# A change to a kernel

A Trainium2 kernel in raw Bass. Each change is traced through the code before it is run; then its result is given, and at the end why.

## The inputs

From the reference program:

~~~python
kernel_name = 'mk_audio_tower_d1_tok_audfeat1024_r4_a05583'
~~~

The reference program's inputs, by name, type and shape:

~~~text
x: float32 [64, 125, 128]
L0_tok_W: float32 [256, 256]
L0_tok_b: float32 [256]
L0_tok_gamma: float32 [256]
L0_tok_beta: float32 [256]
L0_attn_Wq: float32 [256, 256]
L0_attn_Wk: float32 [256, 256]
L0_attn_Wv: float32 [256, 256]
L0_attn_Wo: float32 [256, 256]
L0_ffn_router_w: float32 [256, 4]
L0_ffn_router_b: float32 [4]
L0_ffn_w1: float32 [4, 256, 1024]
L0_ffn_w3: float32 [4, 256, 1024]
L0_ffn_w2: float32 [4, 1024, 256]
~~~

## The kernel

This version passes the check below. Parts that the changes do not touch are left out, as marked.

~~~python
from contextlib import ExitStack
import concourse.bass as bass
from concourse import mybir
F32 = mybir.dt.float32
F32R = mybir.dt.float32r
I32 = mybir.dt.int32
U32 = mybir.dt.uint32
ALU = mybir.AluOpType
ACT = mybir.ActivationFunctionType
AX = mybir.AxisListType
CLIPS, SEQ, HEADS, HD = 64, 64, 16, 16
DM = HEADS * HD
TOKENS = CLIPS * SEQ
TILE = 128
PAIRS = TOKENS // (2 * TILE)
EXPERTS, FF = 4, 1024
KC = DM // 128
# ... lines 18 to 25 left out
C = {}
# ... lines 27 to 30 left out
    C[_name] = (_at, _at + _width)
# ... lines 32 to 59 left out
def wait(eng, sem, value):
    if not isinstance(value, int) or value > 0:
        eng.wait_ge(sem, value)
# ... lines 63 to 74 left out
class Shared:
    def __init__(self, nc, ctx):
        def sb(name, shape, dt=F32):
            return ctx.enter_context(nc.sbuf_tensor(name, shape, dt))
# ... lines 79 to 98 left out
def attention_phase(nc, patches, w_tok, vecs, w_qkv, w_o, w_r, consts, w13, w2, out, rows, shared):
    with ExitStack() as ctx:
        def sb(name, shape, dt=F32):
            return ctx.enter_context(nc.sbuf_tensor(name, shape, dt))
        def sem(name):
            return ctx.enter_context(nc.semaphore(name))
# ... lines 105 to 111 stand in the diff
        def k(name):
            return K[:, C[name][0]:C[name][1]]
        pt = sb("pt", [128, 2, KC, 128])
# ... lines 115 to 121 left out
        mv2 = sb("mv2", [128, 2, 2])
        sd2 = sb("sd2", [128, 2])
        rs2 = sb("rs2", [128, 2])
# ... lines 125 to 148 stand in the diff
        sd3 = sb("sd3", [128, 2])
        rs3 = sb("rs3", [128, 2])
        xrow = [sb(f"xrow{s}", [128, 2, ROW]) for s in range(2)]
        xnT = sb("xnT", [128, 2, KC, 128])
# ... lines 153 to 156 left out
        rk = sb("rk", [128, 2, 4])
        mask = [sb(f"mask{s}", [128, 2, 4]) for s in range(2)]
# ... lines 159 to 191 left out
        tabf = sb("tabf", [128, 2 * BLOCKS])
        padrow = sb("padrow", [1, EXPERTS], I32)
        chosen = shared.chosen
# ... lines 195 to 206 stand in the diff
        S["scat_hi"], S["scat_lo"] = shared.scat_hi, shared.scat_lo
        block = ctx.enter_context(nc.Block())
        @block.sync
        def _(sp):
            for dst, src, ready in ((K[:, :], consts, "embed_in"), (wtok[:, :, :], w_tok, "embed_in"),
                                    (vec[:, :, :], vecs[:, 0:3 * DM].rearrange("p (a n) -> p a n", a=3), "embed_in"),
                                    (rbias[:, :], vecs[:, 3 * DM:3 * DM + 4], "const_in"), (wqkv[:, :, :], w_qkv, "const_in"),
                                    (wo[:, :, :], w_o, "const_in"), (wr[:, :, :], w_r, "const_in")):
                if ready == "const_in" and src is w_qkv:
                    sp.dma_start(pt[:, :, :, :], patches[0]).then_inc(S["pt_in"], 16)
                sp.dma_start(dst, src).then_inc(S[ready], 16)
            def write_padding():
                sp.wait_ge(S["pad_ready"], 1)
                sp.wait_ge(S["padrow_ready"], 1)
                for e in range(EXPERTS):
                    end = sp.value_load(padrow[0:1, e:e + 1], min_val=e * REGION, max_val=e * REGION + TOKENS - 2 * TILE)
                    for at, tiles in ((0, 4), (BLOCK, 2)):
# ... lines 224 to 227 left out
            def step(i, par, front, att, back, route):
# ... lines 229 to 233 left out
                if back:
                    wait(sp, S["x2_ready"], i)
                    sp.dma_start(out[bass.ds((i - 1) * 256, 256), :].rearrange("(u p) n -> p u n", p=128),
                                 x2[:, :, :]).then_inc(S["out_stored"], 16)
                if att:
                    wait(sp, S["h_ready"], i + 1)
                    sp.dma_start(held[:, :, :], h[par][:, :, :]).then_inc(S["held_in"], 16)
# ... lines 241 to 245 left out
            sp.wait_ge(S["out_stored"], 16 * PAIRS)
        @block.tensor
        def _(pe):
            pe.wait_ge(S["embed_in"], 16 * 3)
            def distances(a, u):
                if u == 1:
                    wait(pe, S["dist_ready"], 4 * a + 2)
                for j in range(8):
                    mm = pe.matmul(DB[j // 4][:, (j % 4) * 128:(j % 4 + 1) * 128], tk[:, u, j, :],
                                   tq[:, u, j, :, :].rearrange("p g q -> p (g q)"), start=True, stop=True)
                mm.then_inc(S["d_done"], 1)
# ... lines 257 to 273 stand in the diff
                    wait(pe, S["pt_in"], 16 * (f + 1))
                    wait(pe, S["tka_ready"], 2 * f - 1)
                    for u in range(2):
                        for c in range(KC):
                            mm = pe.matmul(M0[:, u * DM:(u + 1) * DM], pt[:, u, c, :], wtok[:, c, :],
                                           start=(c == 0), stop=(c == KC - 1))
                    mm.then_inc(S["e_done"], 1)
                if att or back:
                    wait(pe, S["tka_ready"], 2 * (i + 1) if att else 2 * PAIRS)
                    wait(pe, S["tkb_ready"], 2 * (i + 1) if att else 2 * PAIRS)
                if back:
                    wait(pe, S["v_ready"], 4 * i)
# ... lines 286 to 293 stand in the diff
                                           v[1 - par][:, u, j, :, :, :].rearrange("p a b c -> p (a b c)"),
                                           start=True, stop=True)
                        mm.then_inc(S["av_done"], 1)
# ... lines 297 to 304 stand in the diff
                    wait(pe, S["an_ready"], 8 * i)
                    for u in range(2):
                        for c in range(2):
                            mm = pe.transpose(M1[:, (2 * u + c) * 128:(2 * u + c + 1) * 128],
                                              an[:, u, c, :, :].rearrange("p a b -> p (a b)"), k("ident"))
                    mm.then_inc(S["at_done"], 1)
                if att:
# ... lines 312 to 321 stand in the diff
                if front:
                    wait(pe, S["hn_ready"], 2 * f + 2)
                    for u in range(2):
                        for c in range(KC):
                            mm = pe.transpose(M3[:, (2 * u + c) * 128:(2 * u + c + 1) * 128],
                                              hn[:, u, c * 128:(c + 1) * 128], k("ident"))
                    mm.then_inc(S["ht_done"], 1)
                if att:
                    densities(a, 1, 1)
                    densities(a, 1, 0)
                if front:
# ... lines 333 to 342 stand in the diff
                        wait(pe, S["den_ready"], 4 * a + 4)
                    for u in range(2):
                        for c in range(KC):
                            mm = pe.transpose(P1[:, (2 * u + c) * 128:(2 * u + c + 1) * 128],
# ... lines 347 to 353 stand in the diff
                        for c in range(KC):
                            mm = pe.matmul(P1[:, u * 4:u * 4 + 4], xnT[:, u, c, :], wr[:, c, :],
                                           start=(c == 0), stop=(c == KC - 1))
# ... lines 357 to 363 stand in the diff
                        for m in range(8):
                            mm = pe.transpose(PS[:, 2 * u + m // 4, (m % 4) * 128:(m % 4 + 1) * 128],
                                              aug[:, u, 1, 2 * m:2 * m + 2, :, :].rearrange("p a b c -> p (a b c)"),
                                              k("ident"))
                        mm.then_inc(S["tk_done"], 1)
                        if att:
                            wait(pe, S["dist_ready"], 4 * a + 3 + u)
                        for m in range(8):
                            mm = pe.matmul(DB[u][:, m * 64:(m + 1) * 64],
                                           aug[:, u, 0, 2 * m:2 * m + 2, :, :].rearrange("p a b c -> p (a b c)"),
                                           k("fold"), start=True, stop=True)
# ... lines 375 to 387 stand in the diff
                    pe.matmul(P1[:, 24:32], k("ones"), msk, start=True, stop=True).then_inc(S["px_done"], 1)
            walk(pe, step)
        @block.vector
        def _(dve):
            dve.memset(aug[:, :, :, :, :, :], 0.0).then_inc(S["zero_ready"], 1)
# ... lines 393 to 400 stand in the diff
                    dve.memset(aug[own, u, 0, :, c, HD + 1:HD + 2], 1.0)
                    dve.memset(aug[own, u, 1, :, c, HD:HD + 1], 1.0)
                    for s in range(2):
                        last = dve.memset(v[s][own, u, :, c, :, HD:VW], 1.0)
                last.then_inc(S["init_ready"], 1)
            dve.wait_ge(S["embed_in"], 16 * 3)
            dve.tensor_copy(base[:, :], k("region")).then_inc(S["init_ready"], 1)
            dve.tensor_copy(tokno[:, :], k("number")).then_inc(S["init_ready"], 1)
            def stats(src, st, mv, p, n1, n2, ready, upto):
                dve.wait_ge(ready, upto)
                for u in range(2):
                    last = dve.bn_stats(st[:, u, :], src(u)).then_inc(S[n1], 1)
                wait_apart(dve, S["passed_dve"], S[n1], 2 * p + 2)
                for u in range(2):
                    last = dve.bn_aggr(mv[:, u, :], st[:, u, :]).then_inc(S[n2], 1)
            def inverse(sd, rs, p, n1, n2):
                dve.wait_ge(S[n1], p + 1)
                dve.reciprocal(rs[:, :], sd[:, :]).then_inc(S[n2], 1)
                dve.wait_ge(S[n2], p + 1)
            def densities(a, u):
                for half in (1, 0):
                    dve.wait_ge(S["p_done"], 4 * a + 2 * u + 2 - half)
# ... lines 423 to 430 left out
            def probabilities(a, u):
                dve.wait_ge(S["e_ready"], 2 * a + u + 1)
                if u == 0:
                    wait(dve, S["av_done"], 2 * a)
                dve.tensor_tensor(prob[:, u, :], dist[:, u, :], den[:, u, :], ALU.mult).then_inc(S["w_ready"], 1)
            def normalise(b, u):
                dve.wait_ge(S["av_done"], 2 * b + u + 1)
                for g in range(2):
                    own = slice(64 * g, 64 * g + 64)
                    den_ps = PS[own, 1 + 2 * u:3 + 2 * u, 0:16 * VW].rearrange(
                        "p k (j c d e) -> p k j c d e", j=4, c=2, d=2)[:, :, :, :, g, HD]
                    dve.reciprocal(rden[own, u, :, :, :], den_ps).then_inc(S["rden_ready"], 1)
                if u == 0:
                    wait(dve, S["at_done"], b)
                for g in range(2):
                    own = slice(64 * g, 64 * g + 64)
                    dve.wait_ge(S["rden_ready"], 4 * b + 2 * u + g + 1)
                    for q in range(2):
                        o_ps = PS[own, 1 + 2 * u + q, 0:16 * VW].rearrange(
                            "p (j c d e) -> p j c d e", j=4, c=2, d=2)[:, :, :, g, 0:HD]
                        dst = an[own, u, :, 4 * q:4 * q + 4, :].rearrange("p c j e -> p j c e")
                        dve.tensor_tensor(dst, o_ps, rden[own, u, q, :, :].unsqueeze(3).to_broadcast([64, 4, 2, HD]),
                                          ALU.mult).then_inc(S["an_ready"], 1)
            def gates(c, par):
                g0 = 5 * c
                dve.wait_ge(S["ex_ready"], c + 1)
                dve.tensor_tensor(mg[:, :, :], ex[:, :, :], mask[par][:, :, :], ALU.mult).then_inc(S["gate_step"], 1)
# ... lines 458 to 462 left out
                dve.tensor_tensor(xrow[par][:, :, DM:DM + 4], mg[:, :, :],
                                  r2[:, :].unsqueeze(2).to_broadcast([128, 2, 4]), ALU.mult).then_inc(S["gate_step"], 1)
                dve.tensor_copy(xrow[par][:, :, DM + 4:DM + 5], tokno[:, :].unsqueeze(2)).then_inc(S["gate_step"], 1)
# ... lines 466 to 468 left out
            def step(i, par, front, att, back, route):
                f, a, b = i + 1, i, i - 1
                if front:
                    dve.wait_ge(S["e_done"], f + 1)
                    wait(dve, S["yn_ready"], 2 * f)
                    dve.tensor_tensor(y[:, :, :], M0[:, :].rearrange("p (u n) -> p u n", u=2),
                                      vec[:, 0:1, :].to_broadcast([128, 2, DM]), ALU.add).then_inc(S["y_ready"], 1)
                    stats(lambda u: y[:, u, :], st1, mv1, f, "st1_ready", "mv1_ready", S["y_ready"], f + 1)
                if isinstance(i, int) and i < 0:
# ... lines 478 to 483 stand in the diff
                if front:
                    inverse(sd1, rs1, f, "sd1_ready", "rs1_ready")
                    wait(dve, S["yg_ready"], f)
# ... lines 487 to 492 stand in the diff
                    stats(lambda u: h[1 - par][:, u, :], st2, mv2, f, "st2_ready", "mv2_ready", S["h_ready"], f + 1)
                if att:
                    densities(a, 0)
                if front:
                    inverse(sd2, rs2, f, "sd2_ready", "rs2_ready")
                    wait(dve, S["ht_done"], f)
                    for u in range(2):
                        dve.tensor_scalar(hn[:, u, :], h[1 - par][:, u, :], mv2[:, u, 0:1], rs2[:, u:u + 1],
                                          ALU.subtract, ALU.mult).then_inc(S["hn_ready"], 1)
                if back:
                    dve.wait_ge(S["wo_done"], i)
                    wait(dve, S["out_stored"], 16 * (i - 1))
                    dve.wait_ge(S["held_in"], 16 * i)
# ... lines 506 to 511 stand in the diff
                    inverse(sd3, rs3, b, "sd3_ready", "rs3_ready")
                    wait(dve, S["scat_hi"], 32 * (i - 2))
                    wait(dve, S["scat_lo"], 32 * (i - 2))
                    for u in range(2):
                        dve.tensor_scalar(xrow[1 - par][:, u, 0:DM], x2[:, u, :], mv3[:, u, 0:1], rs3[:, u:u + 1],
                                          ALU.subtract, ALU.mult).then_inc(S["xn_ready"], 1)
                if att:
                    densities(a, 1)
                    add_density(a, 1)
                if front:
                    for u in range(2):
                        dve.wait_ge(S["v_done"], 2 * f + u + 1)
                        for c in range(2):
                            own = slice(64 * c, 64 * c + 64)
                            dve.tensor_copy(v[1 - par][own, u, :, c, :, 0:HD],
                                            PS[own, 2 * u + 1, 0:DM].rearrange("p (j g e) -> p j g e", j=8, g=2))\
                               .then_inc(S["v_ready"], 1)
                        dve.wait_ge(S["sq_ready"], 2 * f + u + 1)
                        if u == 0:
                            wait(dve, S["xy_done"], f)
                        dve.tensor_reduce(nrm[:, u, :, :].rearrange("p a b -> p (a b)"),
                                          sq[:, u, :].rearrange("p (a e) -> p a e", e=HD), AX.X, ALU.add)\
                           .then_inc(S["nrm_ready"], 1)
                        dve.wait_ge(S["nrm_ready"], 2 * f + u + 1)
                        dve.tensor_scalar(nrm[:, u, 0, :], nrm[:, u, 0, :], 0.25, None, ALU.mult).then_inc(S["nq_ready"], 1)
                        dve.wait_ge(S["nq_ready"], 2 * f + u + 1)
                        nq = nrm[:, u, 0, :].unsqueeze(2).to_broadcast([128, HEADS, 2])
                        nk = nrm[:, u, 1, :].unsqueeze(2).to_broadcast([128, HEADS, 2])
                        clip = k("clip").unsqueeze(1).to_broadcast([128, HEADS, 2])
# ... lines 541 to 550 stand in the diff
                                      rbias[:, :].unsqueeze(1).to_broadcast([128, 2, 4]), ALU.add).then_inc(S["lg_ready"], 1)
                    dve.wait_ge(S["lg_ready"], i)
                    g0 = 4 * b
                    for u in range(2):
                        other = lg[:, u, :].unsqueeze(1).to_broadcast([128, 4, 4])
                        this = lg[:, u, :].unsqueeze(2).to_broadcast([128, 4, 4])
                        dve.tensor_tensor(gt[:, u, :, :], other, this, ALU.is_gt).then_inc(S["gt_ready"], 1)
                        dve.tensor_tensor(ge[:, u, :, :], other, this, ALU.is_ge).then_inc(S["ge_ready"], 1)
                    dve.tensor_reduce(m1[:, :, 0], lg[:, :, :], AX.X, ALU.max).then_inc(S["rk_ready"], 1)
                    dve.wait_ge(S["gt_ready"], 4 * b + 2)
                    dve.wait_ge(S["ge_ready"], 4 * b + 2)
                    dve.tensor_tensor(gt[:, :, :, :].rearrange("p u i j -> p u (i j)"),
                                      gt[:, :, :, :].rearrange("p u i j -> p u (i j)"),
                                      k("after").unsqueeze(1).to_broadcast([128, 2, 16]), ALU.mult).then_inc(S["gt_ready"], 1)
                    dve.tensor_tensor(ge[:, :, :, :].rearrange("p u i j -> p u (i j)"),
                                      ge[:, :, :, :].rearrange("p u i j -> p u (i j)"),
                                      k("before").unsqueeze(1).to_broadcast([128, 2, 16]), ALU.mult).then_inc(S["ge_ready"], 1)
                    dve.wait_ge(S["gt_ready"], 4 * b + 3)
                    dve.wait_ge(S["ge_ready"], 4 * b + 3)
                    dve.tensor_tensor(gt[:, :, :, :], gt[:, :, :, :], ge[:, :, :, :], ALU.add).then_inc(S["gt_ready"], 1)
                    dve.wait_ge(S["rk_ready"], 2 * b + 1)
                    wait(dve, S["ex_ready"], b)
                    dve.tensor_tensor(lm[:, :, :], lg[:, :, :], m1[:, :, :].to_broadcast([128, 2, 4]), ALU.subtract)\
                       .then_inc(S["lm_ready"], 1)
                    dve.wait_ge(S["gt_ready"], 4 * b + 4)
                    dve.tensor_reduce(rk[:, :, :].rearrange("p u e -> p (u e)"),
                                      gt[:, :, :, :].rearrange("p u i j -> p (u i) j"), AX.X, ALU.add)\
# ... lines 578 to 584 stand in the diff
                    probabilities(a, 0)
                if front:
                    dve.wait_ge(S["tk_done"], 2 * f + 1)
                    if att:
                        dve.wait_ge(S["d_done"], 2 * a + 2)
                    dve.tensor_copy(tk[:, 0, 4:8, :], M1[:, :].rearrange("p (m n) -> p m n", m=4))\
                       .then_inc(S["tkb_ready"], 1)
                if front:
                    dve.wait_ge(S["tk_done"], 2 * f + 2)
                    dve.tensor_copy(tk[:, 1, 4:8, :], M3[:, :].rearrange("p (m n) -> p m n", m=4))\
                       .then_inc(S["tkb_ready"], 1)
# ... lines 596 to 607 stand in the diff
            n = [0]
            def link(ins):
                n[0] += 1
                ins.then_inc(S["tab_step"], 1)
                dve.wait_ge(S["tab_step"], n[0])
            dve.wait_ge(S["slot_step"], 14 * (PAIRS - 1) + 4)
            link(dve.tensor_tensor(cnt[:, :], base[:, :], k("region"), ALU.subtract))
            link(dve.tensor_tensor(cmpb[:, :, :], cnt[:, :].unsqueeze(2).to_broadcast([128, 4, 9]),
                                   k("steps").unsqueeze(1).to_broadcast([128, 4, 9]), ALU.is_gt))
# ... lines 617 to 620 left out
            link(dve.tensor_tensor(past[:, :, :], k("blockno").unsqueeze(1).to_broadcast([128, 4, BLOCKS]),
                                   cum[:, :].unsqueeze(2).to_broadcast([128, 4, BLOCKS]), ALU.is_ge))
            link(dve.tensor_tensor(be[:, :], past[:, 0, :], past[:, 1, :], ALU.add))
            link(dve.tensor_tensor(be[:, :], be[:, :], past[:, 2, :], ALU.add))
            link(dve.tensor_tensor(bs[:, :, :], past[:, 0:3, :], nb[:, 0:3].unsqueeze(2).to_broadcast([128, 3, BLOCKS]),
                                   ALU.mult))
            link(dve.tensor_tensor(bt1[:, :], k("blockno"), bs[:, 0, :], ALU.subtract))
            link(dve.tensor_tensor(bt1[:, :], bt1[:, :], bs[:, 1, :], ALU.subtract))
            link(dve.tensor_tensor(bt1[:, :], bt1[:, :], bs[:, 2, :], ALU.subtract))
            link(dve.tensor_scalar(bt1[:, :], bt1[:, :], float(BLOCK), None, ALU.mult))
            link(dve.tensor_scalar(bt2[:, :], be[:, :], float(REGION), None, ALU.mult))
            link(dve.tensor_tensor(brow[:, :], bt1[:, :], bt2[:, :], ALU.add))
            link(dve.tensor_scalar(bt1[:, :], brow[:, :], -1.0, float(EXPERTS * REGION), ALU.mult, ALU.add))
            link(dve.tensor_tensor(bt2[:, :], bt1[:, :], past[:, 3, :], ALU.mult))
# ... lines 635 to 637 left out
            link(dve.tensor_scalar(chosen[:, :, 0], past[:, 0, :], -1.0, 1.0, ALU.mult, ALU.add))
            for e in (1, 2):
                link(dve.tensor_tensor(chosen[:, :, e], past[:, e - 1, :], past[:, e, :], ALU.subtract))
            link(dve.tensor_copy(chosen[:, :, 3], past[:, 2, :]))
# ... lines 642 to 648 stand in the diff
                act.activation(sd[:, :], mv[:, :, 1], ACT.Sqrt, bias=k(eps)).then_inc(S[n2], 1)
            def distances(a, u):
                act.wait_ge(S["d_done"], 2 * a + u + 1)
# ... lines 652 to 660 left out
            def split(f, u):
                act.wait_ge(S["qk_done"], 2 * f + u + 1)
                wait(act, S["nrm_ready"], 2 * f + u - 1 if u else 2 * f)
                act.activation(sq[:, u, :], PS[:, 2 * u, :], ACT.Square).then_inc(S["sq_ready"], 1)
                if u == 0:
                    wait(act, S["tq_done"], 2 * f)
                for c in range(2):
                    own = slice(64 * c, 64 * c + 64)
                    act.activation(aug[own, u, :, :, c, 0:HD],
                                   PS[own, 2 * u, :].rearrange("p (a h e) -> p a h e", a=2, h=HEADS), ACT.Copy)\
                       .then_inc(S["data_ready"], 1)
# ... lines 672 to 676 left out
            def factors(f, a, u, att):
                act.wait_ge(S["tk_done"], 2 * f + u + 1)
                if att and u == 0:
                    act.wait_ge(S["d_done"], 2 * a + 2)
                act.activation(tk[:, u, 0:4, :].rearrange("p a b -> p (a b)"), PS[:, 2 * u, :], ACT.Copy)\
                   .then_inc(S["tka_ready"], 1)
                act.wait_ge(S["tq_done"], 2 * f + u + 1)
                for g in range(2):
                    own = slice(64 * g, 64 * g + 64)
                    act.activation(tq[own, u, :, g, :], DB[u][own, :].rearrange("p (m q) -> p m q", m=8),
                                   ACT.Copy).then_inc(S["tq_ready"], 1)
            def step(i, par, front, att, back, route):
                f, a, b = i + 1, i, i - 1
                if front:
                    deviation(mv1, sd1, f, "eps_tok", "mv1_ready", "sd1_ready", "rs1_ready")
                if att:
                    distances(a, 0)
                if back:
# ... lines 695 to 708 stand in the diff
                if back:
                    deviation(mv3, sd3, b, "eps_ln", "mv3_ready", "sd3_ready", "rs3_ready")
                if att:
                    roots(a, 0)
                if front:
                    split(f, 0)
                if back:
                    act.wait_ge(S["xnt_done"], i)
                    wait(act, S["lg_done"], b)
                    act.activation(xnT[:, :, :, :].rearrange("p a b c -> p (a b c)"), P1[:, :], ACT.Copy)\
                       .then_inc(S["xnT_ready"], 1)
                if att:
                    roots(a, 1)
                act.preload_act_table_set("natural_log_exp_and_others")
                if front:
# ... lines 724 to 730 left out
                if back:
                    act.wait_ge(S["lm_ready"], i)
                    wait(act, S["gate_step"], 5 * b)
                    act.activation(ex[:, :, :], lm[:, :, :], ACT.Exp).then_inc(S["ex_ready"], 1)
                if front:
                    factors(f, a, 1, att)
                if back:
                    act.wait_ge(S["px_done"], i)
                    wait(act, S["slot_ready"], 2 * b)
                    act.activation(px[:, :, :, :].rearrange("p a b c -> p (a b c)"), P1[:, 16:32], ACT.Copy)\
# ... lines 741 to 743 left out
        def _(pool):
# ... lines 745 to 749 left out
            pool.tensor_copy(pad[:, :, DM + 4:DM + 5], k("dump").unsqueeze(2)).then_inc(S["pad_ready"], 1)
            def step(i, par, front, att, back, route):
                f, a, b = i + 1, i, i - 1
                if route:
# ... lines 754 to 760 stand in the diff
                    link(1, pool.tensor_tensor(slot[:, 0, :], px[:, 0, 0, :], base[:, :], ALU.add))
                    link(2, pool.tensor_tensor(mid[:, :], px[:, 1, 0, :], base[:, :], ALU.add))
                    link(3, pool.tensor_tensor(slot[:, 1, :], px[:, 0, 1, :], mid[:, :], ALU.add))
                    link(4, pool.tensor_tensor(base[:, :], px[:, 1, 1, :], mid[:, :], ALU.add))
                    if isinstance(c, int) and c == PAIRS - 2:
                        pool.tensor_copy(padrow[:, :], base[0:1, :]).then_inc(S["padrow_ready"], 1)
                        pool.wait_ge(S["padrow_ready"], 1)
                    link(5, pool.tensor_tensor(slot[:, :, :], slot[:, :, :], mask[par][:, :, :], ALU.mult))
                    link(6, pool.tensor_tensor(t2[:, :, 0:1], mask[par][:, :, 0:1], mask[par][:, :, 1:2], ALU.add))
                    link(7, pool.tensor_tensor(t2[:, :, 1:2], t2[:, :, 0:1], mask[par][:, :, 2:3], ALU.add))
                    link(8, pool.tensor_tensor(t3[:, :, 0:1], slot[:, :, 1:2], mask[par][:, :, 0:1], ALU.mult))
                    link(9, pool.tensor_tensor(t3[:, :, 1:3], slot[:, :, 2:4], t2[:, :, :], ALU.mult))
# ... lines 773 to 782 left out
                if front:
# ... lines 784 to 788 left out
                    if back:
                        pool.wait_ge(S["held_in"], 16 * i)
                    pool.tensor_tensor(h[1 - par][:, :, :], yg[:, :, :], vec[:, 2:3, :].to_broadcast([128, 2, DM]),
                                       ALU.add).then_inc(S["h_ready"], 1)
                if route:
                    if isinstance(c, int) and c == PAIRS - 1:
                        pool.wait_ge(S["pad_out"], 16 * (2 * EXPERTS + 1))
                    wait_apart(pool, S["passed_pool"], S["gate_step"], 5 * c + 5)
                    for u in range(2):
                        for ix, done in ((ihi, "scat_hi"), (ilo, "scat_lo")):
                            pool.indirect_dma_start(rows[:, :], bass.IndirectOffsetOnAxis(ap=ix[:, u, :], axis=0),
                                                    xrow[par][:, u, :], None).then_inc(S[done], 16)
                if att:
                    for u in range(2):
                        pool.wait_ge(S["ra_ready"], 2 * a + u + 1)
# ... lines 804 to 809 stand in the diff
        def sb(name, shape, dt=F32):
            return ctx.enter_context(nc.sbuf_tensor(name, shape, dt))
        def sem(name):
            return ctx.enter_context(nc.semaphore(name))
# ... lines 814 to 820 left out
        wah = sb("wah", [128, FCH, 2, KC, 128], F32R)
        wal = sb("wal", [128, FCH, 2, KC, 128], F32R)
        wbh = sb("wbh", [128, FCH, DM], F32R)
        wbl = sb("wbl", [128, FCH, DM], F32R)
        xh = [sb(f"xh{s}", [128, KC, BLOCK], F32R) for s in range(2)]
# ... lines 826 to 831 left out
        PS = ctx.enter_context(nc.psum_tensor("PB", [128, 8, 512], F32))
        names = """ident_in gsel_ready gsum_ready gate_ready tok_ready t_done xh_ready xl_ready wah_ready wal_ready wbh_ready
            wbl_ready h1_done h3_done act1_ready hid_ready hh_ready hl_ready o_done oy_act oy_dve added passed_pool""".split()
        S = {n: sem(n) for n in names}
# ... lines 836 to 849 left out
        def _(sp):
            sp.dma_start(ident[:, :], consts[:, 0:128]).then_inc(S["ident_in"], 16)
            sp.wait_ge(shared.scat_hi, 32 * PAIRS)
            sp.wait_ge(shared.scat_lo, 32 * PAIRS)
# ... lines 854 to 893 left out
        def _(pe):
            pe.wait_ge(S["ident_in"], 16)
            def transpose_x(i):
                pe.wait_ge(S["x_in"], 16 * (i + 1))
                wait(pe, S["xh_ready"], KC * i)
                wait(pe, S["xl_ready"], KC * i)
                for c in range(KC):
                    for r in range(4):
                        mm = pe.transpose(PS[:, T + c, r * 128:(r + 1) * 128], xg[:, r, c * 128:(c + 1) * 128],
                                          ident[:, :])
                mm.then_inc(S["t_done"], 1)
            def hidden(i, par, c):
# ... lines 906 to 908 left out
                pe.wait_ge(S["xh_ready"], KC * (i + 1))
                pe.wait_ge(S["xl_ready"], KC * (i + 1))
                for w, (bank, used, done) in enumerate(((H1, "act1_ready", "h1_done"), (H3, "hid_ready", "h3_done"))):
                    wait(pe, S[used], n - 1)
                    for m in range(KC):
                        for t, (a, b) in enumerate(((wah, xh[par]), (wah, xl[par]), (wal, xh[par]))):
                            mm = pe.matmul(PS[:, bank + c % 2, :], a[:, c, w, m, :], b[:, m, :],
                                           start=(m == 0 and t == 0), stop=(m == KC - 1 and t == 2))
                    mm.then_inc(S[done], 1)
            def output(i, c):
# ... lines 919 to 926 left out
                for r in range(4):
                    for t, (a, b) in enumerate(((hh, wbh), (hh, wbl), (hl, wbh))):
                        mm = pe.matmul(PS[:, O + r // 2, (r % 2) * DM:(r % 2 + 1) * DM],
# ... lines 930 to 932 left out
                mm.then_inc(S["o_done"], 1)
# ... lines 934 to 946 left out
        def high(act, src, dst, ready):
            act.activation(dst, src, ACT.Copy).then_inc(S[ready], 1)
        def low(dve, src, hi, dst, ready):
            dve.tensor_tensor(dst, src, hi.bitcast(F32), ALU.subtract).then_inc(S[ready], 1)
        @block.scalar
        def _(act):
# ... lines 953 to 973 left out
            def body(i, par, first, last):
                for c in range(FCH):
# ... lines 976 to 978 left out
                    act.activation(act1[:, c % 2, :], PS[:, H1 + c % 2, :], ACT.Silu).then_inc(S["act1_ready"], 1)
# ... lines 980 to 1003 left out
        def _(dve):
# ... lines 1005 to 1014 left out
            def split_x(i, par):
                wait(dve, S["h3_done"], FCH * (i - 1))
                for c in range(KC):
                    dve.wait_ge(S["xh_ready"], KC * i + c + 1)
                    low(dve, PS[:, T + c, :], xh[par][:, c, :], xl[par][:, c, :], "xl_ready")
            def rows_out(i):
# ... lines 1021 to 1023 left out
                for r in range(2, 4):
                    dve.tensor_scalar(oy[:, r, :], PS[:, O + 1, (r - 2) * DM:(r - 1) * DM], gate[:, r:r + 1], None,
                                      ALU.mult).then_inc(S["oy_dve"], 1)
# ... lines 1027 to 1084 left out
def layout(x, L0_tok_W, L0_tok_b, L0_tok_gamma, L0_tok_beta, L0_attn_Wq, L0_attn_Wk, L0_attn_Wv, L0_attn_Wo,
# ... lines 1086 to 1093 left out
    wo = L0_attn_Wo.T.reshape(8, 2, HD, DM).transpose(0, 2, 1, 3).reshape(128, 2, DM)
# ... lines 1095 to 1120 left out
~~~

## The check

Each version is built for the chip and then run in the instruction-level simulator with its race detector on. The run must end, and the outputs must be finite and agree with the reference within bounds. A version can fail by a data race, a semaphore race, a deadlock, NaN or inf, wrong values, a read of memory that it has not written, or a refusal by the build. The simulator fills memory that was never written with NaN and refuses most reads of bytes that still belong to an earlier tile.

## Change 1, to the kernel above

~~~diff
--- before.py
+++ after.py
@@ -105,7 +105,11 @@
         K = sb("K", [128, NCONST])
         wtok = sb("wtok", [128, KC, DM])
         wqkv = sb("wqkv", [128, KC, 3 * DM])
+        wqkvh = sb("wqkvh", [128, KC, 3 * DM], F32R)
+        wqkvl = sb("wqkvl", [128, KC, 3 * DM], F32R)
         wo = sb("wo", [128, 2, DM])
+        woh = sb("woh", [128, 2, DM], F32R)
+        wol = sb("wol", [128, 2, DM], F32R)
         wr = sb("wr", [128, KC, EXPERTS])
         vec = sb("vec", [128, 3, DM])
         rbias = sb("rbias", [128, EXPERTS])
@@ -125,24 +129,29 @@
         h = [sb(f"h{s}", [128, 2, DM]) for s in range(2)]
         held = sb("held", [128, 2, DM])
         hn = sb("hn", [128, 2, DM])
-        hnT = sb("hnT", [128, 2, KC, 128])
+        hnTh = sb("hnTh", [128, 2, KC, 128], F32R)
+        hnTl = sb("hnTl", [128, 2, KC, 128], F32R)
         sq = sb("sq", [128, 2, 2 * DM])
         nrm = sb("nrm", [128, 2, 2, HEADS])
         aug = sb("aug", [128, 2, 2, HEADS, 2, R])
-        xb = sb("xb", [128, 2, 2, 2, HEADS])
-        yb = sb("yb", [128, 2, 2, HEADS])
+        xb = sb("xb", [128, 2, 2, 2, 2, HEADS])
+        yb = sb("yb", [128, 2, 2, 2, 2, HEADS])
         v = [sb(f"v{s}", [128, 2, 8, 2, 2, VW]) for s in range(2)]
         tk = sb("tk", [128, 2, 8, 128])
         tq = sb("tq", [128, 2, 8, 2, 64])
-        xT = sb("xT", [64, 2, 128])
-        ybd = sb("ybd", [64, HEADS * 64])
+        xs = sb("xs", [128, 2, 128], F32R)
+        yh = sb("yh", [128, 64], F32R)
+        yl = sb("yl", [128, 64], F32R)
+        ybdh = sb("ybdh", [128, HEADS, 64], F32R)
+        ybdl = sb("ybdl", [128, HEADS, 64], F32R)
         dist = sb("dist", [128, 2, 1024])
         den = sb("den", [128, 2, 1024])
         dsum = sb("dsum", [128, 2, 1024])
         prob = sb("prob", [128, 2, 1024])
         rden = sb("rden", [128, 2, 2, 4, 2])
         an = sb("an", [128, 2, 2, 8, HD])
-        at = sb("at", [128, 2, 2, 2, 64])
+        ath = sb("ath", [128, 2, 2, 2, 64], F32R)
+        atl = sb("atl", [128, 2, 2, 2, 64], F32R)
         x2 = sb("x2", [128, 2, DM])
         st3 = sb("st3", [128, 2, 6])
         mv3 = sb("mv3", [128, 2, 2])
@@ -195,12 +204,14 @@
         PS = ctx.enter_context(nc.psum_tensor("PS", [128, 8, 512], F32))
         M0, M1, M2, M3, P0, D0, D1, P1 = (PS[:, n, :] for n in range(8))
         DB, PB = (D0, D1), (P0, P1)
+        def at_bank(u):
+            return M1[:, u * 256:(u + 1) * 256].rearrange("p (c g q) -> p c g q", c=2, g=2)
         names = """const_in pt_in e_done y_ready st1_ready mv1_ready sd1_ready rs1_ready yn_ready yg_ready h_ready held_in
-            st2_ready mv2_ready sd2_ready rs2_ready hn_ready ht_done hnT_ready qk_done v_done sq_ready data_ready
-            v_ready nrm_ready nq_ready aug_ready tk_done tka_ready tkb_ready tq_done tq_ready xy_done xt_ready ybd_ready
+            st2_ready mv2_ready sd2_ready rs2_ready hn_ready ht_done hnT_ready hnTl_ready qk_done v_done sq_ready data_ready
+            v_ready nrm_ready nq_ready aug_ready tk_done tka_ready tkb_ready tq_done tq_ready xy_done xs_hi xs_ready yh_ready yl_ready ybd_ready
             d_done p_done dist_ready den_ready dsum_ready ra_ready rb_ready c_ready ln_ready e_ready w_ready
-            av_done rden_ready an_ready at_done at_ready wo_done x2_ready st3_ready mv3_ready sd3_ready rs3_ready
-            xn_ready xnt_done xnT_ready lg_done lg_ready gt_ready ge_ready rk_ready mask_ready lm_ready ex_ready
+            av_done rden_ready an_ready at_done at_ready atl_ready wo_done x2_ready st3_ready mv3_ready sd3_ready rs3_ready
+            xn_ready xnt_done xnT_ready lg_done lg_ready gt_ready ge_ready rk_ready headready lm_ready ex_ready
             px_done px_ready gate_step gate_ready tok_step slot_step slot_ready out_stored
             zero_ready padzero_ready init_ready tab_step pad_ready padrow_ready tab_ready pad_out embed_in passed_pe passed_dve passed_pool""".split()
         S = {n: sem(n) for n in names}
@@ -257,17 +268,20 @@
             def densities(a, u, g):
                 if u == 1:
                     wait(pe, S["den_ready"], 4 * a + 2 - g)
-                pe.matmul(PB[g][:, :], xT[:, u, :], ybd[:, g * 512:(g + 1) * 512],
-                          start=True, stop=True).then_inc(S["p_done"], 1)
-            def project(u):
-                for c in range(KC):
-                    mm = pe.matmul(PS[:, 2 * u, :], hnT[:, u, c, :], wqkv[:, c, 0:2 * DM],
-                                   start=(c == 0), stop=(c == KC - 1))
-                mm.then_inc(S["qk_done"], 1)
-                for c in range(KC):
-                    mm = pe.matmul(PS[:, 2 * u + 1, 0:DM], hnT[:, u, c, :], wqkv[:, c, 2 * DM:3 * DM],
-                                   start=(c == 0), stop=(c == KC - 1))
-                mm.then_inc(S["v_done"], 1)
+                wait(pe, S["ybd_ready"], 4 * a + 4 - 2 * g)
+                own = slice(g * 8, g * 8 + 8)
+                pe.matmul(PB[g][:, :], xs[:, u, :], ybdh[:, own, :].rearrange("p h q -> p (h q)"), start=True, stop=False)
+                pe.matmul(PB[g][:, :], xs[:, u, :], ybdl[:, own, :].rearrange("p h q -> p (h q)"), start=False, stop=True)\
+                  .then_inc(S["p_done"], 1)
+            def project(f, u):
+                for bank, n0, n1, done in ((2 * u, 0, 2 * DM, "qk_done"), (2 * u + 1, 2 * DM, 3 * DM, "v_done")):
+                    for t, (x, w) in enumerate(((hnTh, wqkvh), (hnTh, wqkvl), (hnTl, wqkvh))):
+                        if t == 2 and u == 0 and bank == 0:
+                            wait(pe, S["hnTl_ready"], f + 1)
+                        for c in range(KC):
+                            mm = pe.matmul(PS[:, bank, 0:n1 - n0], x[:, u, c, :], w[:, c, n0:n1],
+                                           start=(t == 0 and c == 0), stop=(t == 2 and c == KC - 1))
+                    mm.then_inc(S[done], 1)
             def step(i, par, front, att, back, route):
                 f, a, b = i + 1, i, i - 1
                 if front:
@@ -286,8 +300,8 @@
                     for u in range(2):
                         wait(pe, S["w_ready"], 2 * b + u + 1)
                         if u == 1:
-                            wait(pe, S["xt_ready"], i + 1 if att else PAIRS)
-                            wait(pe, S["ybd_ready"], i + 1 if att else PAIRS)
+                            wait(pe, S["xs_ready"], i + 1 if att else PAIRS)
+                            wait(pe, S["yl_ready"], i + 1 if att else PAIRS)
                         for j in range(8):
                             bank = PS[:, 1 + 2 * u + j // 4, (j % 4) * 4 * VW:(j % 4 + 1) * 4 * VW]
                             mm = pe.matmul(bank, prob[:, u, j * 128:(j + 1) * 128],
@@ -297,8 +311,8 @@
                 if att:
                     wait(pe, S["tq_ready"], 4 * a + 4)
                     distances(a, 0)
-                    wait(pe, S["xt_ready"], a + 1)
-                    wait(pe, S["ybd_ready"], a + 1)
+                    wait(pe, S["xs_ready"], a + 1)
+                    wait(pe, S["yl_ready"], a + 1)
                     wait(pe, S["px_ready"], i - 1)
                     densities(a, 0, 1)
                 if back:
@@ -312,10 +326,12 @@
                     densities(a, 0, 0)
                 if back:
                     wait(pe, S["at_ready"], 2 * i)
-                    for u in range(2):
-                        for g in range(2):
-                            mm = pe.matmul(M2[:, u * DM:(u + 1) * DM], at[:, u, g, :, :].rearrange("p c q -> p (c q)"), wo[:, g, :],
-                                           start=(g == 0), stop=(g == 1))
+                    wait(pe, S["atl_ready"], 2 * i)
+                    for u in range(2):
+                        for t, (x, w) in enumerate(((ath, woh), (ath, wol), (atl, woh))):
+                            for g in range(2):
+                                mm = pe.matmul(M2[:, u * DM:(u + 1) * DM], x[:, u, g, :, :].rearrange("p c q -> p (c q)"),
+                                               w[:, g, :], start=(t == 0 and g == 0), stop=(t == 2 and g == 1))
                     mm.then_inc(S["wo_done"], 1)
                 if att:
                     distances(a, 1)
@@ -333,10 +349,10 @@
                     wait(pe, S["hnT_ready"], f + 1)
                     if isinstance(i, int) and i < 0:
                         pe.wait_ge(S["const_in"], 16 * 4)
-                        pe.wait_ge(S["init_ready"], 6)
+                        pe.wait_ge(S["init_ready"], 10)
                     if back:
                         wait(pe, S["x2_ready"], i)
-                    project(0)
+                    project(f, 0)
                 if back:
                     wait(pe, S["xn_ready"], 2 * i)
                     if att:
@@ -347,7 +363,7 @@
                                               xrow[1 - par][:, u, c * 128:(c + 1) * 128], k("ident"))
                     mm.then_inc(S["xnt_done"], 1)
                 if front:
-                    project(1)
+                    project(f, 1)
                 if back:
                     wait(pe, S["xnT_ready"], i)
                     for u in range(2):
@@ -357,7 +373,7 @@
                     mm.then_inc(S["lg_done"], 1)
                 if front:
                     for u in range(2):
-                        wait(pe, S["aug_ready"], 4 * (2 * f + u + 1))
+                        wait(pe, S["aug_ready"], 6 * (2 * f + u + 1))
                         wait(pe, S["data_ready"], 2 * (2 * f + u + 1))
                         wait(pe, S["sq_ready"], 2 * f + u + 1)
                         wait(pe, S["v_ready"], 4 * f + 2 * u + 2)
@@ -375,13 +391,14 @@
                         mm.then_inc(S["tq_done"], 1)
                     wait_apart(pe, S["passed_pe"], S["den_ready"], 4 * a + 4 if att else 0)
                     for u in range(2):
-                        pe.transpose(P0[0:64, u * 128:(u + 1) * 128], xb[:, u, :, :, :].rearrange("p a b c -> p (a b c)"),
+                        pe.transpose(P0[:, u * 128:(u + 1) * 128], xb[:, u, :, :, :, :].rearrange("p s a b c -> p (s a b c)"),
                                      k("ident"))
-                        mm = pe.matmul(P0[32 * u:32 * u + 32, 256:320], yb[:, u, :, :].rearrange("p a b -> p (a b)"),
-                                       k("fold"), start=True, stop=True)
+                    for u in range(2):
+                        mm = pe.matmul(P0[:, 256:320], yb[:, u, :, :, :, :].rearrange("p s a b c -> p (s a b c)"),
+                                       k("fold"), start=(u == 0), stop=(u == 1))
                     mm.then_inc(S["xy_done"], 1)
                 if back:
-                    wait(pe, S["mask_ready"], i)
+                    wait(pe, S["headready"], i)
                     wait(pe, S["lg_ready"], i)
                     msk = mask[1 - par][:, :, :].rearrange("p a b -> p (a b)")
                     pe.matmul(P1[:, 16:24], k("tri"), msk, start=True, stop=True)
@@ -393,8 +410,9 @@
             for s in range(2):
                 dve.memset(v[s][:, :, :, :, :, :], 0.0).then_inc(S["zero_ready"], 1)
             dve.memset(tq[:, :, :, :, :], 0.0).then_inc(S["zero_ready"], 1)
-            dve.memset(xb[:, :, :, :, :], 0.0).then_inc(S["init_ready"], 1)
-            dve.wait_ge(S["zero_ready"], 4)
+            dve.memset(yb[:, :, :, :, :, :], 0.0).then_inc(S["zero_ready"], 1)
+            dve.memset(xb[:, :, :, :, :, :], 0.0).then_inc(S["init_ready"], 1)
+            dve.wait_ge(S["zero_ready"], 5)
             for c in range(2):
                 for u in range(2):
                     own = slice(64 * c, 64 * c + 64)
@@ -478,6 +496,13 @@
                     dve.wait_ge(S["const_in"], 16 * 4)
                     dve.tensor_scalar(wqkv[:, :, 0:DM], wqkv[:, :, 0:DM], -2.0, None, ALU.mult).then_inc(S["init_ready"], 1)
                     dve.wait_ge(S["init_ready"], 6)
+                    dve.tensor_copy(wqkvh[:, :, :], wqkv[:, :, :]).then_inc(S["init_ready"], 1)
+                    dve.tensor_copy(woh[:, :, :], wo[:, :, :]).then_inc(S["init_ready"], 1)
+                    dve.wait_ge(S["init_ready"], 8)
+                    dve.tensor_tensor(wqkvl[:, :, :], wqkv[:, :, :], wqkvh[:, :, :].bitcast(F32), ALU.subtract)\
+                       .then_inc(S["init_ready"], 1)
+                    dve.tensor_tensor(wol[:, :, :], wo[:, :, :], woh[:, :, :].bitcast(F32), ALU.subtract)\
+                       .then_inc(S["init_ready"], 1)
                 if back:
                     normalise(b, 0)
                     normalise(b, 1)
@@ -487,6 +512,12 @@
                     for u in range(2):
                         dve.tensor_scalar(y[:, u, :], y[:, u, :], mv1[:, u, 0:1], rs1[:, u:u + 1], ALU.subtract,
                                           ALU.mult).then_inc(S["yn_ready"], 1)
+                if back:
+                    for u in range(2):
+                        dve.wait_ge(S["at_ready"], 2 * b + 2)
+                        dve.tensor_tensor(atl[:, u, :, :, :].rearrange("p g c q -> p c g q"), at_bank(u),
+                                          ath[:, u, :, :, :].bitcast(F32).rearrange("p g c q -> p c g q"), ALU.subtract)\
+                           .then_inc(S["atl_ready"], 1)
                 if route:
                     gates(i - 2, par)
                 if front:
@@ -506,6 +537,11 @@
                     dve.tensor_tensor(x2[:, :, :], M2[:, :].rearrange("p (u n) -> p u n", u=2), held[:, :, :],
                                       ALU.add).then_inc(S["x2_ready"], 1)
                     stats(lambda u: x2[:, u, :], st3, mv3, b, "st3_ready", "mv3_ready", S["x2_ready"], i)
+                if front:
+                    dve.wait_ge(S["hnT_ready"], f + 1)
+                    dve.tensor_tensor(hnTl[:, :, :, :].rearrange("p a b c -> p (a b c)"), M3[:, :],
+                                      hnTh[:, :, :, :].rearrange("p a b c -> p (a b c)").bitcast(F32), ALU.subtract)\
+                       .then_inc(S["hnTl_ready"], 1)
                 if att:
                     add_density(a, 0)
                 if back:
@@ -541,10 +577,13 @@
                         neg = k("negclip").unsqueeze(1).to_broadcast([128, HEADS, 2])
                         dve.tensor_tensor(aug[:, u, 0, :, :, HD], nq, clip, ALU.mult).then_inc(S["aug_ready"], 1)
                         dve.tensor_tensor(aug[:, u, 1, :, :, HD + 1], nk, clip, ALU.mult).then_inc(S["aug_ready"], 1)
-                        dve.scalar_tensor_tensor(out=xb[:, u, u, :, :].rearrange("p c h -> p h c"), in0=nk, scalar=1.0,
-                                                 in1=neg, op0=ALU.subtract, op1=ALU.mult).then_inc(S["aug_ready"], 1)
-                        dve.scalar_tensor_tensor(out=yb[:, u, :, :].rearrange("p c h -> p h c"), in0=nq, scalar=1.0,
-                                                 in1=neg, op0=ALU.subtract, op1=ALU.mult).then_inc(S["aug_ready"], 1)
+                        for copy in range(2):
+                            dve.scalar_tensor_tensor(out=xb[:, u, copy, u, :, :].rearrange("p c h -> p h c"), in0=nk,
+                                                     scalar=1.0, in1=neg, op0=ALU.subtract, op1=ALU.mult)\
+                               .then_inc(S["aug_ready"], 1)
+                            dve.scalar_tensor_tensor(out=yb[:, u, copy, u, :, :].rearrange("p c h -> p h c"), in0=nq,
+                                                     scalar=1.0, in1=neg, op0=ALU.subtract, op1=ALU.mult)\
+                               .then_inc(S["aug_ready"], 1)
                 if back:
                     dve.wait_ge(S["lg_done"], i)
                     dve.tensor_tensor(lg[:, :, :], P1[:, 0:8].rearrange("p (u e) -> p u e", u=2),
@@ -578,7 +617,7 @@
                        .then_inc(S["rk_ready"], 1)
                     dve.wait_ge(S["rk_ready"], 2 * b + 2)
                     wait(dve, S["slot_ready"], 2 * (i - 2))
-                    dve.tensor_scalar(mask[1 - par][:, :, :], rk[:, :, :], 1.5, None, ALU.is_lt).then_inc(S["mask_ready"], 1)
+                    dve.tensor_scalar(mask[1 - par][:, :, :], rk[:, :, :], 1.5, None, ALU.is_lt).then_inc(S["headready"], 1)
                     dve.tensor_copy(ge[:, 0, 0, 0:1], k("one")).then_inc(S["ge_ready"], 1)
                     dve.wait_ge(S["ge_ready"], 4 * b + 4)
                 if att:
@@ -596,12 +635,16 @@
                     dve.wait_ge(S["xy_done"], f + 1)
                     if att:
                         dve.wait_ge(S["p_done"], 4 * a + 4)
-                    dve.tensor_copy(xT[:, :, :], P0[0:64, 0:256].rearrange("p (u n) -> p u n", u=2))\
-                       .then_inc(S["xt_ready"], 1)
-                    dve.tensor_tensor(ybd[:, :].rearrange("p (h q) -> p h q", h=HEADS),
-                                      P0[0:64, 256:320].unsqueeze(1).to_broadcast([64, HEADS, 64]),
-                                      K[0:64, C["head"][0]:C["head"][1]].unsqueeze(2).to_broadcast([64, HEADS, 64]),
-                                      ALU.mult).then_inc(S["ybd_ready"], 1)
+                    xT = P0[:, 0:256].rearrange("p (u n) -> p u n", u=2)
+                    yT = P0[:, 256:320]
+                    dve.tensor_copy(xs[:, :, :], xT).then_inc(S["xs_hi"], 1)
+                    wait(dve, S["ybd_ready"], 4 * f)
+                    dve.tensor_copy(yh[:, :], yT).then_inc(S["yh_ready"], 1)
+                    dve.wait_ge(S["xs_hi"], f + 1)
+                    dve.tensor_tensor(xs[64:128, :, :], xT[64:128], xs[64:128, :, :].bitcast(F32), ALU.subtract)\
+                       .then_inc(S["xs_ready"], 1)
+                    dve.wait_ge(S["yh_ready"], f + 1)
+                    dve.tensor_tensor(yl[:, :], yT, yh[:, :].bitcast(F32), ALU.subtract).then_inc(S["yl_ready"], 1)
                 if att:
                     probabilities(a, 1)
             walk(dve, step)
@@ -642,7 +685,7 @@
         @block.scalar
         def _(act):
             act.wait_ge(S["embed_in"], 16 * 3)
-            act.wait_ge(S["zero_ready"], 4)
+            act.wait_ge(S["zero_ready"], 5)
             def deviation(mv, sd, p, eps, n1, n2, used):
                 act.wait_ge(S[n1], 2 * p + 2)
                 wait(act, S[used], p)
@@ -695,14 +738,12 @@
                     act.wait_ge(S["at_done"], i)
                     wait(act, S["wo_done"], b)
                     for u in range(2):
-                        act.activation(at[:, u, :, :, :].rearrange("p g c q -> p c g q"),
-                                       M1[:, u * 256:(u + 1) * 256].rearrange("p (c g q) -> p c g q", c=2, g=2),
-                                       ACT.Copy).then_inc(S["at_ready"], 1)
+                        act.activation(ath[:, u, :, :, :].rearrange("p g c q -> p c g q"), at_bank(u), ACT.Copy).then_inc(S["at_ready"], 1)
                 if front:
                     deviation(mv2, sd2, f, "eps_ln", "mv2_ready", "sd2_ready", "rs2_ready")
                     act.wait_ge(S["ht_done"], f + 1)
                     wait(act, S["v_done"], 2 * f)
-                    act.activation(hnT[:, :, :, :].rearrange("p a b c -> p (a b c)"), M3[:, :], ACT.Copy)\
+                    act.activation(hnTh[:, :, :, :].rearrange("p a b c -> p (a b c)"), M3[:, :], ACT.Copy)\
                        .then_inc(S["hnT_ready"], 1)
                 if att:
                     distances(a, 1)
@@ -754,7 +795,7 @@
                     c = i - 2
                     s0 = 14 * c
                     pool.wait_ge(S["px_ready"], c + 1)
-                    pool.wait_ge(S["mask_ready"], c + 1)
+                    pool.wait_ge(S["headready"], c + 1)
                     def link(n, ins):
                         ins.then_inc(S["slot_step"], 1)
                         pool.wait_ge(S["slot_step"], s0 + n)
@@ -804,6 +845,16 @@
                         pool.wait_ge(S["rb_ready"], 2 * a + u + 1)
                         pool.tensor_tensor(dist[:, u, :], dist[:, u, :], dsum[:, u, :], ALU.add)\
                             .then_inc(S["c_ready"], 1)
+                if front:
+                    for g in (1, 0):
+                        own = slice(g * 8, g * 8 + 8)
+                        head = K[:, C["head"][0] + g * 8:C["head"][0] + g * 8 + 8].unsqueeze(2).to_broadcast([128, 8, 64])
+                        for part, dst, ready in ((yh, ybdh, "yh_ready"), (yl, ybdl, "yl_ready")):
+                            pool.wait_ge(S[ready], f + 1)
+                            if att:
+                                pool.wait_ge(S["p_done"], 4 * a + 4)
+                            pool.tensor_tensor(dst[:, own, :], part[:, :].bitcast(F32).unsqueeze(1).to_broadcast([128, 8, 64]),
+                                               head, ALU.mult).then_inc(S["ybd_ready"], 1)
             walk(pool, step)
 def mixture_phase(nc, rows, w13, w2, consts, out, shared):
     with ExitStack() as ctx:
~~~

### Trace

1. Hunks in order.
- New F32R tiles `wqkvh`, `wqkvl`, `woh`, `wol`; `hnT` and `at` become hi/lo pairs; `xb`, `yb` gain a copy axis; `xT`, `ybd` give way to `xs`, `yh`, `yl`, `ybdh`, `ybdl` on 128 partitions.
- `at_bank(u)` views M1; new semaphores; `mask_ready` is renamed `headready` in the list and at four uses.
- PE: `densities` waits `ybd_ready`, two matmuls; `project` and the `wo` product take three terms; `init_ready` 6 to 10; `aug_ready` 4 to 6; P0 is written on 128 partitions.
- DVE: `yb` memset, `zero_ready` 5; weight splits; `atl` from M1; `hnTl` from M3; doubled `xb`/`yb` writes; `xs`, `yh`, `yl` from P0.
- ACT: `zero_ready` 5; copies into `ath`, `hnTh`.
- Pool: `ybdh`, `ybdl` from `yh`, `yl` and `head`.

2. Counts. `zero_ready`: `aug` 1, `v` 2, `tq` 1, `yb` 1, total 5, as both waits ask. `init_ready`: `xb` 1, `last` once per c 2, `base`, `tokno` 2, the scale 1, total 6, the old constant; four more give 10. `aug_ready`: 2 + 2·2 = 6 per u. `ybd_ready`: 4 per front trip, g=1 first; `4*a+4-2*g` is 2 for g=1 and 4 for g=0 at a=0, and 62, 64 at a=15. Every count is reachable.

3. Space. Added per partition: `wqkvh`/`wqkvl` 2·6144, `woh`/`wol` 2·2048, second `hnT` 2048, second `at` 2048, `xb` +512, `yb` +768, `yh`/`yl` 512, second `ybd` 4096: 26368 bytes. The total cannot be formed, since several tiles are left out.

4. Operand legality. Pool reads `yh`, `yl`, `K` and writes `ybdh`, `ybdl`, all SBUF. Each new DVE subtraction has one PSUM input and one SBUF input; `xT[64:128]` and `xs[64:128]` both start at partition 64. ACT writes to F32R have the form of `high`, and the DVE subtractions into F32R the form of `low`, in the mixture phase. Whether Pool may write an F32R output, the Trainium skill does not say, so this stays open. Each name gets its first write before its first read: `yb` by memset, `xs`/`yh`/`yl` at i=-1, weights before `init_ready` 10.

5. M1 has a new reader, DVE forming `atl`. It waits `at_ready` 2b+2, after both ACT copies, so no two engines share the bank. Is the next PE write of M1 ordered after it? In a step with `front` that write is `project(f, 0)` (bank 1, v), which follows `wait(pe, S["atl_ready"], 2 * i)` in the same step; at i=15 it is the `prob`·`v` product of step 16, behind the same wait. `ath` and `atl` are rewritten after `wo_done` b, DVE inheriting that wait through `at_ready`. M1 is closed.

6. M3 likewise. DVE reads it after `hnT_ready` f+1. The next PE write is `project(f, 1)` bank 3, behind the `hnTl_ready` f+1 wait inside `project(f, 0)`. DVE places `hnTl` after `x2`, which needs `wo_done`, issued earlier on PE; no cycle arises. Rewriting `hnTl` follows ACT's `wait(act, S["v_done"], 2 * f)`. Nothing is left open here.

7. P0 readers at the end of DVE step i. Before, the last read incremented `ybd_ready`, and PE waited for it. Now the reads increment `xs_hi`, `yh_ready`, `xs_ready`, `yl_ready`; PE waits `xs_ready` and `yl_ready` a+1 before `densities(a, 0, 1)`, and those two follow waits on the first two. `xs` is overwritten after `p_done` 4a+4; `yh` and `yl` after `ybd_ready` 4f; Pool overwrites `ybdh`/`ybdl` after `p_done` 4a+4. A cycle? Pool step i reaches the `ybd` block after `ra_ready`/`rb_ready` of pair a, which hang on densities of pair a, which need `ybd_ready` from Pool step i-1. The chain points backwards only.

8. Semaphore crossings. `dve.wait_ge(S["init_ready"], 8)` follows a wait for 6, and the two subtractions issue after it, so 8 is met only by the two copies. PE's `ybd_ready` wait for 4a+2 is an inner value of four increments, all on one engine and attached to engine instructions. Increments 4a+5 onward sit behind `yh_ready` a+2, which follows `xy_done`, issued after both PE waits. The Trainium skill, GPSIMD Engine Reference, warns that consecutive Pool instructions are no barrier between cores; here each core reads only its own 16 partitions and runs its shares in turn, so the second completion implies the first. No ambiguous wait is found.

9. PSUM groups. `P0[:, 256:320]`: u=0 starts, u=1 adds, with both transposes moved ahead so that none falls inside the group. `yb[:, u, copy, u]` holds data and the other u slot stays zero, so the sum places each u in its own rows. In the `wo` product the u=1 group starts after u=0 has stopped; the Trainium skill, PSUM — Partial Sum Buffer, states that a start clears bits and not data, so u=0's result survives.

10. Row layout. `p (s a b c)` gives row = 64s + 32a + 16b + c. The transposed `xb` has rows 0 to 63 and 64 to 127 equal; `xs` keeps hi above and lo below. The y rows are doubled the same way. The product is Σ over 128 rows of `xs`·`ybdh` plus `xs`·`ybdl`, which equals (xh+xl)(yh+yl) only if the head mask on partitions 64 to 127 repeats that on 0 to 63.

11. Does it repeat? The passing code read `K[0:64, C["head"][0]:C["head"][1]]`, an explicit slice, where other constants use all partitions through `k(...)`. The new code reads `K[:, C["head"][0] + g * 8:...]`. The diff has no hunk in the lines that build `consts`, so the table is unchanged; those lines are left out. Three cases follow. A mask of the form partition mod 16 equals head repeats, and the result is full precision. A table zero below row 64 drops the xl terms, leaving x rounded to F32R, an error that may or may not exceed the bounds. Any other mask of zeros and ones multiplies only the small xl rows, so the error is of the same order. All partitions of `K` are loaded by the DMA, so the read is of written memory in every case.

12. The rename. The semaphore list, the DVE increment, the PE wait and the Pool wait all say `headready`; `gates` waits `ex_ready`. Any use of `mask_ready` in omitted lines would be unseen; none is printed.

13. Weighing. No printed line gives a certain fault. The possible ones, in the order met: a build refusal on space or on the Pool F32R output; then wrong values from the mask rows 64 to 127, limited to low-order terms. The riskiest new access is the DVE read of M3 against the PE write in `project(f, 1)`, closed by `wait(pe, S["hnTl_ready"], f + 1)`. The forecast is a pass.

Verdict before the run: it passes the check (chance of passing: 66 in 100).

### Result

The version passed the check.

## Why change 1 passed

A near version failed with a data race:

~~~text
PsumBankConflict: PSUM bank conflict (core 0): DVE READ(PS) and the earlier Activation READ(PS) both use PSUM bank 1, partitions 0-31, and nothing orders them: the earlier instruction is Activation instruction #47 and engine DVE is only synchronized with Activation instructions through #46.
Prior Instruction I-3415 : ACT Activation out=[dt.float32r@ath_set+256:[[512, 128], [64, 2], [128, 2], [1, 64]]] in=[dt.float32@PS_set+768:[[4096, 128], [1, 256]], 0, 1, 0] func=ActivationFunctionType.Copy  update:S[at_ready]++1
[cut]
~~~

From that version to this one:

~~~diff
--- before.py
+++ after.py
@@ -515,5 +515,5 @@
                 if back:
                     for u in range(2):
-                        dve.wait_ge(S["at_ready"], 2 * b + u + 1)
+                        dve.wait_ge(S["at_ready"], 2 * b + 2)
                         dve.tensor_tensor(atl[:, u, :, :, :].rearrange("p g c q -> p c g q"), at_bank(u),
                                           ath[:, u, :, :, :].bitcast(F32).rearrange("p g c q -> p c g q"), ALU.subtract)\
~~~

The change gives the transposed result in M1 (PSUM bank 1) a second reader. ACT copies `at_bank(0)` and then `at_bank(1)` into `ath`, each copy adding 1 to `at_ready`; DVE reads the same halves to form `atl`. Both halves, columns 0 to 255 and 256 to 511, lie in one bank on all partitions.

The rule comes from the Trainium skill, PSUM — Partial Sum Buffer: two engines on one bank and quadrant collide, read against read and at disjoint columns too. The message applies the same rule.

The line that keeps it right is `dve.wait_ge(S["at_ready"], 2 * b + 2)`: DVE enters the bank only after both ACT copies of pair b complete. The near version waited `2 * b + u + 1`, which is 1 at b=0, u=0. That orders DVE after the copy whose `ath` half it needs, while the second copy may still be reading the bank. The message names that second copy: I-3415 reads `PS_set+768` (512 + 256, bank 1, column 256) and writes `ath_set+256`, with DVE synchronized only through #46. The DVE read is the `atl` subtraction for u=0, because for u=1 both versions wait for `2 * b + 2`. Before the change ACT alone read this result, so no such pair existed. The collision on a chip is not run.

The trace in hindsight. Step 5 decided it: "It waits `at_ready` 2b+2, after both ACT copies". Two steps hold false words. Step 1: "at four uses"; the diff renames it in the list and at three uses, the DVE increment, the PE wait and the Pool wait. Step 4: "Each new DVE subtraction has one PSUM input and one SBUF input"; the subtractions into `wqkvl` and `wol` read two SBUF inputs, which both start at partition 0. Neither slip bears on the outcome, and the sum in step 3 stands. The result settles the space doubt (step 3) and the Pool F32R output (step 4) for the build, and the mask doubt (step 11) only as far as the check's bounds. Steps 3, 7, 11 and 12 rested on left-out lines.

To carry over. When a change adds a second engine reading a PSUM result that another engine evacuates in column pieces of one bank, check that the new wait counts all of the first engine's reads of that bank and quadrant, not only the piece whose data is needed.
